# A change to a kernel

A Trainium2 kernel in raw Bass. Each change is traced through the code before it is run; then its result is given, and at the end why.

## The inputs

From the reference program:

~~~python
kernel_name = 'mk_adaln_attn_ffn_d1_seqx_r8_363b51'
~~~

The reference program's inputs, by name, type and shape:

~~~text
x: float32 [128, 32, 256]
itok_B_1_198: int32 [128]
itok_B_0_6: int32 [128]
L0_cond_weights: float32 [200, 32, 32]
L0_attn_W_qkv: float32 [8192, 256]
L0_attn_W_z: float32 [4096, 256]
L0_attn_W_b: float32 [32, 256]
L0_attn_W_a: float32 [32, 256]
L0_attn_conv_w: float32 [8192, 1, 4]
L0_attn_dt_bias: float32 [32]
L0_attn_A_log: float32 [32]
L0_attn_norm_w: float32 [128]
L0_attn_W_out: float32 [256, 4096]
L0_cond2_W: float32 [256, 256]
L0_cond2_A: float32 [8, 16, 256]
L0_cond2_Bm: float32 [8, 256, 16]
L0_cond2_scalings: float32 [8]
L0_ffn_W1: float32 [1024, 256]
L0_ffn_W2: float32 [256, 1024]
L0_ffn_W3: float32 [1024, 256]
~~~

## The kernel

This version passes the check below. Parts that the changes do not touch are left out, as marked.

~~~python
from contextlib import ExitStack
import numpy as np
import concourse.bass as bass
from concourse import mybir
F32 = mybir.dt.float32
F32R = mybir.dt.float32r
I32 = mybir.dt.int32
U32 = mybir.dt.uint32
ALU = mybir.AluOpType
ACT = mybir.ActivationFunctionType
P = 128
B, T, HID = 128, 32, 256
NTOK = B * T
QB = P // T
NQUAD = NTOK // P
CH = 512
NCH = NTOK // CH
QC = CH // P
BC = CH // T
KH = HID // P
NKH, NVH, HD, TAPS = 16, 32, 128, 4
NV = NVH // NKH
NSETS = 200
RW = 2 * T + 2
NAD, RANK = 8, 16
FF = 1024
FT = FF // P
NU = NV * NCH
def build_program(nc, x, itok_set, itok_ad, cond_w, w_qk, w_vz, w_o, w_ab, gate_col, norm_w,
                  lora_w, lora_a, lora_b, scal_col, ad_col, w1, w3, w2, had, ident_in, out):
    with ExitStack() as ctx:
        def sb(name, shape, dt=F32):
            return ctx.enter_context(nc.sbuf_tensor(name, shape, dt))
        def sem(name):
            return ctx.enter_context(nc.semaphore(name))
        gathered_d = nc.dram_tensor("gathered_d", [B, T * T], F32, kind="Internal").ap()
        prods_d = nc.dram_tensor("prods_d", [NKH, B, T, RW], F32, kind="Internal").ap()
        mix_d = nc.dram_tensor("mix_d", [NKH, B, NV, T, T], F32, kind="Internal").ap()
        gates_d = nc.dram_tensor("gates_d", [2 * NVH, NTOK], F32, kind="Internal").ap()
        cums_d = nc.dram_tensor("cums_d", [B, NVH, T], F32, kind="Internal").ap()
# ... lines 41 to 57 left out
        wqk_in = sb("wqk_in", [P, 4 * P + 8])
        wqk_hi = sb("wqk_hi", [P, 4, P], F32R)
        wqk_lo = sb("wqk_lo", [P, 4, P], F32R)
        taps_qk = sb("taps_qk", [P, 2, TAPS])
        wvz_in = sb("wvz_in", [P, 8 * P + 8])
        wvz_hi = sb("wvz_hi", [P, 8, P], F32R)
        wvz_lo = sb("wvz_lo", [P, 8, P], F32R)
        taps_v = sb("taps_v", [P, NV, TAPS])
        wo_in = sb("wo_in", [P, NV * HID])
        wo = sb("wo", [P, NV, HID])
        nw = sb("nw", [P, 1])
        conv = sb("conv", [P, 2, CH])
        qkT = sb("qkT", [P, 2, 2, CH])
        sqq = sb("sqq", [P, CH])
        rows = sb("rows", [P, 2, QC, RW])
        vT = sb("vT", [P, CH])
        vtok = sb("vtok", [P, CH])
        gateT = sb("gateT", [P, CH])
        yT = sb("yT", [P, 2, CH])
        ysq = sb("ysq", [P, CH])
        ms = sb("ms", [P, 2, QC])
        rstd = sb("rstd", [P, 2, QC])
        small = sb("small", [P, 8])
        idx = sb("idx", [P, 2], I32)
        def bank(name, n=1):
            return ctx.enter_context(nc.psum_tensor(name, [P, 512 * n], F32))
        psA, psB, psT, psO, psR, psS = (bank(n) for n in ("psA", "psB", "psT", "psO", "psR", "psS"))
        psW = bank("psW", 2)
        psRv = psR[:, 0:QC * RW].rearrange("p (q c) -> p q c", c=RW)
        psWv = psW[:, :].rearrange("p (q o) -> p q o", o=HID)
        ld_x, ld_idx, ld_gath, st_gath, ld_cw, ld_const, ld_gates = map(sem, (
            "ld_x", "ld_idx", "ld_gath", "st_gath", "ld_cw", "ld_const", "ld_gates"))
        ld_xs = [sem("ld_xs_even"), sem("ld_xs_odd")]
        st_prods = [sem("st_prods_even"), sem("st_prods_odd")]
        zero_cw, cond_mm, cond_hi, cond_lo, gate_mm, gate_ev, wab_split = map(sem, (
            "zero_cw", "cond_mm", "cond_hi", "cond_lo", "gate_mm", "gate_ev", "wab_split"))
        g_act, g_dve, g_sum, st_gates, st_cums, consts_set, zero_mix = map(sem, (
            "g_act", "g_dve", "g_sum", "st_gates", "st_cums", "consts_set", "zero_mix"))
        ld_wqk, ld_wvz, ld_wo, wqk_used, wvz_used, wqk_ready, wvz_ready = map(sem, (
            "ld_wqk", "ld_wvz", "ld_wo", "wqk_used", "wvz_used", "wqk_ready", "wvz_ready"))
        q_mm, k_mm, q_tap, k_tap, q_conv, k_conv, q_ready, k_ready, qk_chain = map(sem, (
            "q_mm", "k_mm", "q_tap", "k_tap", "q_conv", "k_conv", "q_ready", "k_ready", "qk_chain"))
        q_sq, prod_mm, rows_ev, ld_prods = map(sem, ("q_sq", "prod_mm", "rows_ev", "ld_prods"))
        ld_gk, diff_ready, dec_ready, solve_chain, mix_ready, st_mix, ld_mix = map(sem, (
            "ld_gk", "diff_ready", "dec_ready", "solve_chain", "mix_ready", "st_mix", "ld_mix"))
        v_mm, z_mm, v_tap, v_chain, v_conv, v_ready, v_tr, v_tok, z_ready = map(sem, (
            "v_mm", "z_mm", "v_tap", "v_chain", "v_conv", "v_ready", "v_tr", "v_tok", "z_ready"))
        o_mm, y_ready, y_sq, out_mm, ms_ready, rstd_ready, acc_done = map(sem, (
            "o_mm", "y_ready", "y_sq", "out_mm", "ms_ready", "rstd_ready", "acc_done"))
        ld_ffn, had_mm, had_ev, had_add, x1_tr, x1_ev, xa_mm, xa_ev, h_mm, h_ev = map(sem, (
            "ld_ffn", "had_mm", "had_ev", "had_add", "x1_tr", "x1_ev", "xa_mm", "xa_ev", "h_mm", "h_ev"))
        up_mm, lin_mm, up_act, hid_ready, ff_mm, ff_add, st_out, msk = map(sem, (
            "up_mm", "lin_mm", "up_act", "hid_ready", "ff_mm", "ff_add", "st_out", "msk"))
        cw_blk = solve[:, 0:NQUAD * P].rearrange("p (q d) -> p q d", d=P)
        xs = solve[:, 4096:4096 + 2 * QC * HID].rearrange("p (b q h) -> p b q h", b=2, q=QC)
        gath = mixbuf[:, 0:T * T]
        cw = mixbuf[:, 1024:1024 + NQUAD * T].rearrange("p (q d) -> p q d", d=T)
        graw = mixbuf[0:2 * NVH, 4096:4096 + NTOK]
        gtmp = mixbuf[0:2 * NVH, 0:NTOK]
        wab_in = wvz_in[:, 0:KH * P].rearrange("p (k n) -> p k n", n=P)
# ... lines 118 to 131 left out
        xa_m = solve[:, 5120:5632]
        up_s = [vT, vtok]
        maskb = sqq[:, 0:B]
        adi = gateT[:, 0:B].bitcast(I32)
        outs = yT[:, :, :].rearrange("p b n -> p (b n)").rearrange("p (q o) -> p q o", o=HID)
        waits_stood = sem("waits_stood")
        def start_at_one(eng, *sems):
            for s in sems:
                eng.sem_inc(s, 1)
        def alone(eng):
            eng.sem_inc(waits_stood, 1)
        block = ctx.enter_context(nc.Block())
        @block.sync
        def _(sp):
# ... lines 146 to 173 left out
            def gate_rows(kk):
                sp.dma_start(gk[:, 0], cums_v[kk]).then_inc(ld_gk, 16)
                sp.dma_start(gk[:, 1], beta_v[kk]).then_inc(ld_gk, 16)
            def products(kk, w0):
                for c in range(NCH):
                    sp.wait_ge(rows_ev, w0 + c + 1 + 1)
                    sp.dma_start(prods_d[kk].rearrange("(c q b) t w -> c (b t) q w", q=QC, b=QB)[c],
                                 rows[:, c % 2]).then_inc(st_prods[c % 2], 16)
                for p in range(2):
                    sp.wait_ge(st_prods[p], (w0 + NCH) * 8 + 16)
            def load_prods(kk):
                sp.dma_start(solve[:, 0:T * RW],
                             prods_d[kk].rearrange("b t w -> b (t w)")).then_inc(ld_prods, 16)
            def store_mix(kk):
                sp.wait_ge(mix_ready, kk + 1)
                sp.dma_start(mix_d[kk].rearrange("b v s t -> b (v s t)"),
                             solve[:, X0:X0 + NV * T * T]).then_inc(st_mix, 16)
            def load_mix(kk):
                sp.wait_ge(st_mix, (kk + 1) * 16)
                src = mix_d[kk].rearrange("(q b) v s t -> b v s q t", b=QB)
                for b in range(QB):
                    for v in range(NV):
                        sp.dma_start(mixT[32 * b:32 * b + 32, v, :, 32 * b:32 * b + 32],
                                     src[b, v]).then_inc(ld_mix, 16)
# ... lines 198 to 207 left out
            load_mix(0)
            with sp.Fori(0, NKH - 1) as i:
                sp.wait_ge(mix_ready, i + 1)
                gate_rows(i + 1)
# ... lines 212 to 231 left out
            outq = out.rearrange("(c q b) t h -> c (b t) q h", q=QC, b=QB)
            with sp.Fori(0, NCH) as c:
                sp.wait_ge(ff_add, c + 1)
                sp.dma_start(outq[c], outs).then_inc(st_out, 16)
            sp.wait_ge(st_out, 16 * NCH)
        @block.gpsimd
        def _(pool):
            pool.wait_ge(ld_idx, 16)
            pool.indirect_dma_start(gath, None, cond_w,
                                    bass.IndirectOffsetOnAxis(ap=idx[:, 0:1].bitcast(U32), axis=0)).then_inc(ld_gath, 16)
            pool.memset(cw_blk, 0.0).then_inc(zero_cw, 1)
            pool.memset(ones[:, :], 1.0)
            pool.memset(half[:, :], -0.5)
            pool.memset(rows[:, :, :, :], 0.0).then_inc(consts_set, 1)
            def split(hi, lo, full, ready, n_hi):
                pool.tensor_copy(hi, full).then_inc(solve_chain, 1)
                pool.wait_ge(solve_chain, n_hi)
                pool.tensor_tensor(lo, full, hi.bitcast(F32), ALU.subtract).then_inc(ready, 1)
# ... lines 250 to 253 left out
            STEPS = T - 1
            def qk_weights(n, ch):
                pool.wait_ge(ld_wqk, (n + 1) * 16)
                alone(pool)
                pool.tensor_copy(taps_qk[:, :, :], wqk_in[:, 4 * P:4 * P + 8].rearrange("p (a b) -> p a b", a=2))
                split(wqk_hi[:, :, :], wqk_lo[:, :, :],
                      wqk_in[:, 0:4 * P].rearrange("p (a b) -> p a b", a=4), wqk_ready, ch + 1)
            def vz_weights(n, ch):
                pool.wait_ge(ld_wvz, (n + 1) * 16)
                pool.wait_ge(ld_wo, (n + 1) * 16)
                alone(pool)
                pool.tensor_copy(taps_v[:, :, :], wvz_in[:, 8 * P:8 * P + 8].rearrange("p (a b) -> p a b", a=2))
                pool.tensor_scalar(wo[:, :, :], wo_in[:, :].rearrange("p (v o) -> p v o", v=NV),
                                   nw[:, 0:1], None, ALU.mult)
                split(wvz_hi[:, :, :], wvz_lo[:, :, :],
                      wvz_in[:, 0:8 * P].rearrange("p (a b) -> p a b", a=8), wvz_ready, ch + 1)
# ... lines 270 to 280 left out
            def differences(kk):
                pool.wait_ge(ld_gk, (kk + 1) * 32)
                for v in range(NV):
                    g = gk[:, 0, v, :]
                    pool.tensor_tensor(dec[:, v], g.unsqueeze(1).broadcast_to([P, T, T]),
                                       g.unsqueeze(2).broadcast_to([P, T, T]), ALU.subtract).then_inc(solve_chain, 1)
            def clamp(kk, base):
                pool.wait_ge(solve_chain, base + 2)
                alone(pool)
                pool.tensor_scalar(dec[:, :, :, :], dec[:, :, :, :], 0.0, None, ALU.min).then_inc(diff_ready, 1)
            def solve_parts(kk, base):
                done = [base]
                def link(ins):
                    ins.then_inc(solve_chain, 1)
                    done[0] += 1
                def after():
                    pool.wait_ge(solve_chain, done[0])
                def norms():
# ... lines 299 to 301 left out
                    diag = flat[:, 0:(T - 1) * (RW + 1) + 1:RW + 1]
                    pool.tensor_scalar(inv_norm[:, 0, :], diag, 1e-24, None, ALU.max)
                    link(pool.tensor_scalar(inv_norm[:, 1, :], prods[:, :, 2 * T], 1e-24, None, ALU.max))
                    after()
                    iv = inv_norm[:, :, :].rearrange("p a t -> p (a t)")
                    link(pool.tensor_tensor(iv, iv, half[:, :], ALU.pow))
                    after()
                    link(pool.tensor_tensor(prods[:, :, 0:2 * T], prods[:, :, 0:2 * T],
                                            inv_norm[:, 0, :].unsqueeze(2).broadcast_to([P, T, 2 * T]), ALU.mult))
                def scale():
                    after()
                    row = inv_norm[:, :, :].rearrange("p a t -> p (a t)")
                    link(pool.tensor_tensor(prods[:, :, 0:2 * T], prods[:, :, 0:2 * T],
                                            row.unsqueeze(1).broadcast_to([P, T, 2 * T]), ALU.mult))
                    after()
                    alone(pool)
                    link(pool.affine_select(out=prods[:, :, T:2 * T], in_=prods[:, :, T:2 * T], compare_op=ALU.is_ge,
                                            fill=0.0, base=0, pattern=[[-1, T], [1, T]], channel_multiplier=0))
                def decays():
                    after()
                    pool.wait_ge(dec_ready, kk + 1)
                    if_first_store(kk)
                    link(pool.tensor_tensor(mix[:, :, :, :], dec[:, :, :, :],
                                            prods[:, :, T:2 * T].unsqueeze(1).broadcast_to([P, NV, T, T]), ALU.mult))
                    after()
                    link(pool.tensor_tensor(dec[:, :, :, :], dec[:, :, :, :],
                                            prods[:, :, 0:T].unsqueeze(1).broadcast_to([P, NV, T, T]), ALU.mult))
                    after()
                    link(pool.tensor_tensor(dec[:, :, :, :], dec[:, :, :, :],
                                            gk[:, 1].unsqueeze(2).broadcast_to([P, NV, T, T]), ALU.mult))
                def step(r):
                    n = T - r
                    tmp = step_tmp[:, 0:NV * r * n].rearrange("p (v s t) -> p v s t", v=NV, s=r)
                    after()
                    link(pool.tensor_tensor(tmp, dec[:, :, 0:r, r].unsqueeze(3).broadcast_to([P, NV, r, n]),
                                            mix[:, :, r, r:T].unsqueeze(2).broadcast_to([P, NV, r, n]), ALU.mult))
                    after()
                    link(pool.tensor_tensor(mix[:, :, 0:r, r:T], mix[:, :, 0:r, r:T], tmp, ALU.subtract))
                def last():
                    after()
                    pool.tensor_tensor(mix[:, :, :, :], mix[:, :, :, :],
                                       gk[:, 1].unsqueeze(3).broadcast_to([P, NV, T, T]),
                                       ALU.mult).then_inc(mix_ready, 1)
                def if_first_store(kk_):
                    if not isinstance(kk_, int):
                        pool.wait_ge(st_mix, kk_ * 16)
                return [norms, scale, decays] + [lambda r=r: step(r) for r in range(T - 1, 0, -1)] + [last]
            N_PARTS = 3 + 2 + 3 + 2 * STEPS
            def rstd_of(u, par):
                pool.wait_ge(ms_ready, u + 1)
                pool.tensor_tensor(rstd[:, par, :], ms[:, par, :], half[:, 0:QC], ALU.pow).then_inc(rstd_ready, 1)
            base = 2
            differences(0)
# ... lines 355 to 357 left out
            base = base + 2 + N_PARTS
            pool.wait_ge(prod_mm, NCH)
            pool.wait_ge(k_conv, NCH)
            qk_weights(1, base)
            base += 1
            EACH = 1 + 2 + N_PARTS + 1
            with pool.Fori(0, NKH - 1) as i:
                b0 = base + i * EACH
                vz_gate(pool, i, out_mm, v_conv, NU, gate_mm)
# ... lines 367 to 370 left out
                for j in range(NU):
                    rstd_of(i * NU + j, j % 2)
                    for part in parts[len(parts) * j // NU:len(parts) * (j + 1) // NU]:
                        part()
                pool.wait_ge(prod_mm, (i + 2) * NCH)
                pool.wait_ge(k_conv, (i + 2) * NCH)
                qk_weights(i + 2, b0 + 3 + N_PARTS)
            vz_gate(pool, NKH - 1, out_mm, v_conv, NU, gate_mm)
            vz_weights(NKH - 1, base + (NKH - 1) * EACH)
            for j in range(NU):
                rstd_of((NKH - 1) * NU + j, j % 2)
        @block.tensor
        def _(pe):
            start_at_one(pe, v_tr, o_mm, out_mm)
            def three(ps, hi, lo, k0, cols):
                n = 0
                for k in range(KH):
                    for w, m in ((hi, xhi), (lo, xhi), (hi, xlo)):
                        mm = pe.matmul(ps, w[:, k0 + k, :], m[:, k, cols], start=(n == 0), stop=(n == 3 * KH - 1))
                        n += 1
                return mm
            pe.wait_ge(zero_cw, 2)
            for g in range(NCH):
                pe.wait_ge(ld_xs[g % 2], 16 * (g // 2 + 1))
                if g:
                    pe.wait_ge(cond_hi, g)
                    pe.wait_ge(cond_lo, g)
                for k in range(KH):
                    for q in range(QC):
                        mm = pe.matmul((psA, psB)[k][:, q * P:(q + 1) * P], xs[:, g % 2, q, k * P:(k + 1) * P],
                                       cw_blk[:, g * QC + q, :], start=True, stop=True)
                mm.then_inc(cond_mm, 1)
            pe.wait_ge(wab_split, 1)
            pe.wait_ge(cond_lo, NCH)
            pe.wait_ge(cond_hi, NCH)
            with pe.Fori(0, NCH // 2) as g2:
                for p, ps in ((0, psT), (1, psO)):
                    g = g2 * 2 + p
                    n = 0
                    pe.wait_ge(gate_ev, g2 * 2 + p + 1)
                    three(ps[:, :], wvz_hi, wvz_lo, 0, bass.ds(g2 * (2 * CH) + p * CH, CH)).then_inc(gate_mm, 1)
            def q_proj(w, c):
                pe.wait_ge(q_conv, w + 0) if not isinstance(w, int) or w > 0 else None
                three(psA[:, :], wqk_hi, wqk_lo, 0, bass.ds(c, CH)).then_inc(q_mm, 1)
            def k_proj(w, c):
                pe.wait_ge(k_conv, w + 0) if not isinstance(w, int) or w > 0 else None
                three(psB[:, :], wqk_hi, wqk_lo, KH, bass.ds(c, CH)).then_inc(k_mm, 1)
            def prods_of(w, par, first):
                pe.wait_ge(q_ready, w + 1)
                pe.wait_ge(k_ready, w + 1)
                if not first:
                    pe.wait_ge(rows_ev, w + 1)
                for q in range(QC):
                    for b in range(QB):
                        t0 = q * P + b * T
                        pe.matmul(psRv[b * T:(b + 1) * T, q, 0:2 * T], qkT[:, par, 0, t0:t0 + T],
                                  qkT[:, par, :, t0:t0 + T], start=True, stop=True)
                pe.wait_ge(q_sq, w + 1)
                for q in range(QC):
                    mm = pe.matmul(psRv[:, q, 2 * T:2 * T + 1], sqq[:, q * P:(q + 1) * P], ones[:, 0:1],
                                   start=True, stop=True)
                mm.then_inc(prod_mm, 1)
            def stage1(w0, first):
                if first:
                    q_proj(0, 0)
                    k_proj(0, 0)
                else:
                    q_proj(w0, 0)
                    k_proj(w0, 0)
                with pe.Fori(0, NCH // 2 - 1) as c2:
                    for p in range(2):
                        w = c2 * 2 + (w0 + p)
                        q_proj(w + 1, c2 * (2 * CH) + (p + 1) * CH)
                        k_proj(w + 1, c2 * (2 * CH) + (p + 1) * CH)
                        prods_of(w, p, False)
                q_proj(w0 + (NCH - 1), (NCH - 1) * CH)
                k_proj(w0 + (NCH - 1), (NCH - 1) * CH)
                prods_of(w0 + (NCH - 2), 0, False)
                prods_of(w0 + (NCH - 1), 1, False)
            def v_proj(u, v, c):
                pe.wait_ge(v_conv, u + 1)
                three(psA[:, :], wvz_hi, wvz_lo, 4 * v, bass.ds(c, CH)).then_inc(v_mm, 1)
            def z_proj(u, v, c):
                pe.wait_ge(z_ready, u + 1)
                three(psB[:, :], wvz_hi, wvz_lo, 4 * v + 2, bass.ds(c, CH)).then_inc(z_mm, 1)
            def turn_v(u):
                pe.wait_ge(v_ready, u + 1 + 1)
                pe.wait_ge(v_tok, u + 1)
                for q in range(QC):
                    mm = pe.transpose(psT[:, q * P:(q + 1) * P], vT[:, q * P:(q + 1) * P], ident[:, :])
                mm.then_inc(v_tr, 1)
            def apply_mix(u, v, c):
                pe.wait_ge(v_tok, u + 1 + 1)
                pe.wait_ge(y_ready, u + 1)
                for q in range(QC):
                    mm = pe.matmul(psO[:, q * P:(q + 1) * P], vtok[:, q * P:(q + 1) * P],
                                   mixbuf[:, bass.ds(v * (NQUAD * P) + c + q * P, P)], start=True, stop=True)
                mm.then_inc(o_mm, 1)
            def out_proj(u, v, par):
                pe.wait_ge(y_sq, u + 1)
                pe.wait_ge(acc_done, u + 1)
                for q in range(QC):
                    pe.matmul(psS[:, q:q + 1], ysq[:, q * P:(q + 1) * P], ones[:, 0:1], start=True, stop=True)
                for q in range(QC):
                    mm = pe.matmul(psWv[:, q, :], yT[:, par, q * P:(q + 1) * P], wo[:, v, :], start=True, stop=True)
                mm.then_inc(out_mm, 1)
            def stage2(i):
                u0 = i * NU
# ... lines 479 to 481 left out
                def slot(u, c, k, head, last):
                    if not last:
                        v_proj(u + 1, (k + 1) % 2, c + (CH if k % 2 else 0))
                    turn_v(u)
                    z_proj(u, k % 2, c)
                    apply_mix(u, k % 2, c)
                    if not head:
                        out_proj(u - 1, (k + 1) % 2, (k + 1) % 2)
                slot(u0, 0, 0, True, False)
                slot(u0 + 1, 0, 1, False, False)
                with pe.Fori(1, NCH - 1) as c:
                    for k in range(2):
                        slot(u0 + c * 2 + k, c * CH, k, False, False)
                slot(u0 + (NU - 2), (NCH - 1) * CH, 0, False, False)
                slot(u0 + (NU - 1), (NCH - 1) * CH, 1, False, True)
                out_proj(u0 + (NU - 1), 1, 1)
            pe.wait_ge(wqk_ready, 1)
            stage1(0, True)
            with pe.Fori(0, NKH - 1) as i:
                pe.wait_ge(wqk_ready, i + 2)
                stage1(i * NCH + NCH, False)
                stage2(i)
            stage2(NKH - 1)
            pe.wait_ge(ld_ffn, 16 * 10)
            for j in range(FT):
                if j >= 2:
                    pe.wait_ge(had_ev, j - 1)
                pe.matmul((psA, psB)[j % 2][:, 0:HID], hads, w2a[:, j, :], start=True, stop=True).then_inc(had_mm, 1)
            pe.wait_ge(had_add, 4)
            for c in range(NCH):
                n0 = c * CH
                pe.wait_ge(acc_done, NKH * NU + 1)
                if c:
                    pe.wait_ge(h_mm, c)
                for k in range(KH):
                    if k or c:
                        pe.wait_ge(x1_ev, KH * c + k)
                    for q in range(QC):
                        mm = pe.transpose(psT[:, q * P:(q + 1) * P], acc[:, c * QC + q, k * P:(k + 1) * P], ident[:, :])
                    mm.then_inc(x1_tr, 1)
                pe.wait_ge(x1_ev, KH * (c + 1))
                if c:
                    pe.wait_ge(xa_ev, c)
                for k in range(KH):
                    mm = pe.matmul(psO[:, :], las[:, k, :], x1T[:, k, :], start=(k == 0), stop=(k == KH - 1))
                mm.then_inc(xa_mm, 1)
                pe.wait_ge(xa_ev, c + 1)
                if c:
                    pe.wait_ge(up_act, FT * c)
                    pe.wait_ge(hid_ready, FT * c)
                for o in range(KH):
                    ps = (psA, psB)[o]
                    for k in range(KH):
                        pe.matmul(ps[:, :], lws[:, k, o * P:(o + 1) * P], x1T[:, k, :], start=(k == 0), stop=False)
                    mm = pe.matmul(ps[:, :], lbs[:, o * P:(o + 1) * P], xa_m, start=False, stop=True)
                mm.then_inc(h_mm, 1)
                pe.wait_ge(h_ev, 2 * (c + 1))
                for m in range(FT):
                    a, bb = ((psA, psB), (psR, psS))[m % 2]
                    n = c * FT + m
                    if m >= 2:
                        pe.wait_ge(hid_ready, n - 1)
                    for ps, w, s in ((a, w1s, up_mm), (bb, w3s, lin_mm)):
                        for k in range(KH):
                            mm = pe.matmul(ps[:, :], w[:, k, m * P:(m + 1) * P], hT[:, k, :], start=(k == 0), stop=(k == KH - 1))
                        mm.then_inc(s, 1)
                pe.wait_ge(hid_ready, FT * (c + 1))
                if c:
                    pe.wait_ge(ff_add, c)
                for q in range(QC):
                    for m in range(FT):
                        mm = pe.matmul(psWv[:, q, :], hidT[:, m, q * P:(q + 1) * P], w2h[:, m, :],
                                       start=(m == 0), stop=(m == FT - 1))
                mm.then_inc(ff_mm, 1)
        @block.scalar
        def _(act):
            start_at_one(act, z_ready, v_tok, v_ready, rows_ev)
            for g in range(NCH):
                act.wait_ge(cond_mm, g + 1)
                act.activation(xhi[:, 0, g * CH:(g + 1) * CH], psA[:, :], ACT.Copy)
                act.activation(xhi[:, 1, g * CH:(g + 1) * CH], psB[:, :], ACT.Copy).then_inc(cond_hi, 1)
            act.sem_inc(gate_ev, 2) if False else None
            act.wait_ge(ld_cw, 16)
            for g in range(NCH):
                if g == 0:
                    act.activation(small[0:1, 6:7], small[0:1, 0:1], ACT.Copy).then_inc(gate_ev, 1)
                act.wait_ge(gate_mm, g + 1) if g else None
                ps = (psT, psO)[g % 2]
                if g == 0:
                    act.activation(small[0:1, 5:6], small[0:1, 0:1], ACT.Copy).then_inc(gate_ev, 1)
                    act.wait_ge(gate_mm, 1)
                act.activation(graw[:, g * CH:(g + 1) * CH], ps[0:2 * NVH, :], ACT.Copy).then_inc(gate_ev, 1)
            a_rows = graw[0:NVH]
            b_rows = graw[NVH:2 * NVH]
            act.wait_ge(gate_ev, NCH + 2)
            act.activation(b_rows, b_rows, ACT.Sigmoid).then_inc(g_act, 1)
            act.activation(small[0:NVH, 4:5], small[0:NVH, 1:2], ACT.Exp).then_inc(g_act, 1)
            act.wait_ge(g_dve, 1)
            act.activation(gtmp[0:NVH], gtmp[0:NVH], ACT.Exp, scale=-1.0).then_inc(g_act, 1)
            act.wait_ge(g_act, 3)
            act.activation(gtmp[0:NVH], gtmp[0:NVH], ACT.Ln, bias=1.0).then_inc(g_act, 1)
            def silu_qk(w, par, first):
                for a, ps, mm, tap in ((0, psA, q_mm, q_tap), (1, psB, k_mm, k_tap)):
                    act.wait_ge(mm, w + 1)
                    if not first:
                        act.wait_ge((q_ready, k_ready)[a], w)
                    act.activation(conv[:, a, :], ps[:, :], ACT.Copy, scale=taps_qk[:, a, TAPS - 1:TAPS]).then_inc(tap, 1)
                for a, cv, rd in ((0, q_conv, q_ready), (1, k_conv, k_ready)):
                    act.wait_ge(cv, w + 1)
                    act.activation(qkT[:, par, 1 - a, :], conv[:, a, :], ACT.Silu).then_inc(rd, 1)
                act.wait_ge(q_ready, w + 1)
                if not first:
                    act.wait_ge(prod_mm, w)
                act.activation(sqq[:, :], qkT[:, par, 1, :], ACT.Square).then_inc(q_sq, 1)
            def rows_out(w, par, first):
                act.wait_ge(prod_mm, w + 1)
                if not first:
                    act.wait_ge(st_prods[par], (w - par) * 8 + 16)
                act.activation(rows[:, par, :, 0:2 * T + 1], psRv[:, :, 0:2 * T + 1], ACT.Copy).then_inc(rows_ev, 1)
            def stage1(w0, first):
                silu_qk(w0, 0, first)
                silu_qk(w0 + 1, 1, False)
                rows_out(w0, 0, first)
                with act.Fori(1, NCH // 2) as c2:
                    for p in range(2):
                        w = c2 * 2 + (w0 + p)
                        silu_qk(w, p, False)
                        rows_out(w - 1, 1 - p, False)
                rows_out(w0 + (NCH - 1), 1, False)
            def tap_v(u, v):
                act.wait_ge(v_mm, u + 1)
                act.wait_ge(v_ready, u + 1)
                act.activation(conv[:, 0, :], psA[:, :], ACT.Copy, scale=taps_v[:, v, TAPS - 1:TAPS]).then_inc(v_tap, 1)
            def silu_v(u):
                act.wait_ge(v_conv, u + 1 + 1)
                act.wait_ge(v_tr, u + 1)
                act.activation(vT[:, :], conv[:, 0, :], ACT.Silu).then_inc(v_ready, 1)
            def stage2(i):
                u0 = i * NU
                act.wait_ge(wvz_ready, i + 1)
                tap_v(u0, 0)
                silu_v(u0)
                def slot(u, k, last):
                    act.wait_ge(v_tr, u + 1 + 1)
                    act.wait_ge(o_mm, u + 1)
                    act.activation(vtok[:, :], psT[:, :], ACT.Copy).then_inc(v_tok, 1)
                    if not last:
                        tap_v(u + 1, 1 - k)
                    act.wait_ge(z_mm, u + 1)
                    act.wait_ge(y_ready, u + 1)
                    act.activation(gateT[:, :], psB[:, :], ACT.Silu).then_inc(z_ready, 1)
                    if not last:
                        silu_v(u + 1)
                    act.wait_ge(y_ready, u + 1 + 1)
                    act.wait_ge(out_mm, u + 1)
                    act.activation(ysq[:, :], yT[:, k, :], ACT.Square).then_inc(y_sq, 1)
                with act.Fori(0, NCH - 1) as c:
                    for k in range(2):
                        slot(u0 + c * 2 + k, k, False)
                slot(u0 + (NU - 2), 0, False)
                slot(u0 + (NU - 1), 1, True)
            def decay_exp(kk):
                act.wait_ge(diff_ready, kk + 1)
                act.activation(dec[:, :, :, :], dec[:, :, :, :], ACT.Exp).then_inc(dec_ready, 1)
# ... lines 646 to 648 left out
            decay_exp(0)
            with act.Fori(0, NKH - 1) as i:
                stage1(i * NCH + NCH, False)
                decay_exp(i + 1)
                stage2(i)
            stage2(NKH - 1)
            for c in range(NCH):
                for o in range(KH):
                    act.wait_ge(h_mm, c + 1)
                    if c:
                        act.wait_ge(lin_mm, FT * c)
                    act.activation(hT[:, o, :], (psA, psB)[o][:, :], ACT.Copy).then_inc(h_ev, 1)
                for m in range(FT):
                    n = c * FT + m
                    act.wait_ge(up_mm, n + 1)
                    if n >= 2:
                        act.wait_ge(hid_ready, n - 1)
                    act.activation(up_s[m % 2][:, :], (psA, psR)[m % 2][:, :], ACT.Silu).then_inc(up_act, 1)
        @block.vector
        def _(dve):
            start_at_one(dve, v_conv, y_ready, acc_done)
            dve.wait_ge(zero_cw, 1)
            dve.wait_ge(ld_cw, 16)
            for b in range(QB):
                last = dve.tensor_copy(cw_blk[32 * b:32 * b + 32, :, 32 * b:32 * b + 32], cw[32 * b:32 * b + 32, :, :])
            last.then_inc(zero_cw, 1)
            for g in range(NCH):
                dve.wait_ge(cond_hi, g + 1)
                for k in range(KH):
                    cols = slice(g * CH, (g + 1) * CH)
                    last = dve.tensor_tensor(xlo[:, k, cols], (psA, psB)[k][:, :], xhi[:, k, cols].bitcast(F32), ALU.subtract)
                last.then_inc(cond_lo, 1)
            a_rows = graw[0:NVH]
            dve.wait_ge(ld_const, 16 * 4)
            dve.wait_ge(gate_ev, NCH + 2)
            dve.tensor_scalar(a_rows, a_rows, small[0:NVH, 0:1], None, ALU.add).then_inc(v_chain, 1)
            dve.wait_ge(v_chain, 1)
            dve.scalar_tensor_tensor(gtmp[0:NVH], a_rows, -1.0, a_rows, ALU.mult, ALU.max).then_inc(g_dve, 1)
            dve.wait_ge(g_act, 4)
            dve.scalar_tensor_tensor(a_rows, a_rows, 0.0, gtmp[0:NVH], ALU.max, ALU.add).then_inc(g_dve, 1)
            dve.wait_ge(g_dve, 2)
            dve.tensor_scalar(a_rows, a_rows, small[0:NVH, 4:5], -1.0, ALU.mult, ALU.mult).then_inc(g_dve, 1)
            dve.wait_ge(g_dve, 3)
            dve.tensor_copy(small[0:1, 6:7], ones[0:1, 0:1]).then_inc(g_dve, 1)
            def tap(dst, ps, w, j):
                d = dst.rearrange("p (b t) -> p b t", t=T)[:, :, j:T]
                s = ps[:, :].rearrange("p (b t) -> p b t", t=T)[:, :, 0:T - j]
                return dve.scalar_tensor_tensor(d, s, w[:, TAPS - 1 - j:TAPS - j], d, ALU.mult, ALU.add)
            def conv_qk(w):
                dve.wait_ge(q_tap, w + 1)
                tap(conv[:, 0, :], psA, taps_qk[:, 0, :], 1).then_inc(qk_chain, 1)
                dve.wait_ge(k_tap, w + 1)
                tap(conv[:, 1, :], psB, taps_qk[:, 1, :], 1).then_inc(qk_chain, 1)
                for n in range(2):
                    for a, ps in ((0, psA), (1, psB)):
                        dve.wait_ge(qk_chain, w * 4 + (2 * n + a + 1 if n == 0 else 3 + a))
                        ins = tap(conv[:, a, :], ps, taps_qk[:, a, :], 2 + n)
                        ins.then_inc(qk_chain if n == 0 else (q_conv, k_conv)[a], 1)
            def stage1(w0):
                with dve.Fori(0, NCH) as c:
                    conv_qk(c + w0)
            def conv_v(u, v):
                dve.wait_ge(v_tap, u + 1)
                for j in (1, 2, 3):
                    if j > 1:
                        dve.wait_ge(v_chain, u * 2 + j)
                    ins = tap(conv[:, 0, :], psA, taps_v[:, v, :], j)
                    ins.then_inc(v_chain if j < 3 else v_conv, 1)
            def gate_y(u, par, head):
                dve.wait_ge(o_mm, u + 1 + 1)
                dve.wait_ge(z_ready, u + 1 + 1)
                if not head:
                    dve.wait_ge(out_mm, u - 1 + 1)
                dve.tensor_tensor(yT[:, par, :], psO[:, :], gateT[:, :], ALU.mult).then_inc(y_ready, 1)
            def add_out(u, par, quad):
                dve.wait_ge(out_mm, u + 1 + 1)
                dve.tensor_scalar(ms[:, par, :], psS[:, 0:QC], 1.0 / HD, 1e-6, ALU.mult, ALU.add).then_inc(ms_ready, 1)
                dve.wait_ge(rstd_ready, u + 1)
                for q in range(QC):
                    a = acc[:, bass.ds(quad + q, 1), :].rearrange("p q o -> p (q o)")
                    last = dve.scalar_tensor_tensor(a, psWv[:, q, :], rstd[:, par, q:q + 1], a, ALU.mult, ALU.add)
                last.then_inc(acc_done, 1)
            def stage2(i):
                u0 = i * NU
                dve.wait_ge(wvz_ready, i + 1)
                conv_v(u0, 0)
                def slot(u, k, quad, head, last):
                    if not last:
                        conv_v(u + 1, 1 - k)
                    gate_y(u, k, head)
                    if not head:
                        add_out(u - 1, 1 - k, quad)
                slot(u0, 0, 0, True, False)
                slot(u0 + 1, 1, 0, False, False)
                with dve.Fori(1, NCH - 1) as c:
                    slot(u0 + c * 2, 0, c * QC - QC, False, False)
                    slot(u0 + c * 2 + 1, 1, c * QC, False, False)
                slot(u0 + (NU - 2), 0, (NCH - 2) * QC, False, False)
                slot(u0 + (NU - 1), 1, (NCH - 1) * QC, False, True)
                add_out(u0 + (NU - 1), 1, (NCH - 1) * QC)
            dve.wait_ge(ld_x, 16)
            dve.wait_ge(wqk_ready, 1)
            stage1(0)
            with dve.Fori(0, NKH - 1) as i:
                dve.wait_ge(wqk_ready, i + 2)
                alone(dve)
# ... lines 755 to 757 left out
            def lin(j, a):
                return a[:, j, :]
            for j in range(FT):
                dve.wait_ge(had_mm, j + 1)
                dve.tensor_copy(w2b[:, j, :], (psA, psB)[j % 2][:, 0:HID]).then_inc(had_ev, 1)
            src, dst = w2b, w2a
            for n, h in enumerate((1, 2, 4)):
# ... lines 765 to 772 left out
            dve.wait_ge(had_add, 3)
            dve.tensor_scalar(w2h, src, 1.0 / np.sqrt(FF), None, ALU.mult).then_inc(had_add, 1)
            dve.wait_ge(ld_ffn, 16 * 10)
            dve.wait_ge(q_sq, NKH * NCH)
# ... lines 777 to 780 left out
            for c in range(NCH):
                for k in range(KH):
                    dve.wait_ge(x1_tr, KH * c + k + 1)
                    if c:
                        dve.wait_ge(h_mm, c)
                    dve.tensor_copy(x1T[:, k, :], psT[:, :]).then_inc(x1_ev, 1)
                dve.wait_ge(xa_mm, c + 1)
                dve.tensor_tensor(xa_m.rearrange("p (b t) -> p b t", t=T), psO[:, :].rearrange("p (b t) -> p b t", t=T),
                                  maskb[:, c * BC:(c + 1) * BC].unsqueeze(2).broadcast_to([P, BC, T]),
                                  ALU.mult).then_inc(xa_ev, 1)
                for m in range(FT):
# ... lines 792 to 794 left out
                    if c:
                        dve.wait_ge(ff_mm, c)
                    dve.tensor_tensor(hidT[:, m, :], (psB, psS)[m % 2][:, :], up_s[m % 2][:, :], ALU.mult).then_inc(hid_ready, 1)
                dve.wait_ge(ff_mm, c + 1)
                if c:
                    dve.wait_ge(st_out, 16 * c)
                dve.tensor_tensor(outs, psWv[:, :, :], acc[:, c * QC:(c + 1) * QC, :], ALU.add).then_inc(ff_add, 1)
def vz_gate(pool, i, out_mm, v_conv, nu, gate_mm):
    if isinstance(i, int) and i == 0:
        return
    pool.wait_ge(gate_mm, NCH)
    pool.wait_ge(out_mm, i * nu + 1)
    pool.wait_ge(v_conv, i * nu + 1)
def kernel(x, itok_B_1_198, itok_B_0_6, L0_cond_weights, L0_attn_W_qkv, L0_attn_W_z, L0_attn_W_b, L0_attn_W_a,
           L0_attn_conv_w, L0_attn_dt_bias, L0_attn_A_log, L0_attn_norm_w, L0_attn_W_out, L0_cond2_W, L0_cond2_A,
           L0_cond2_Bm, L0_cond2_scalings, L0_ffn_W1, L0_ffn_W2, L0_ffn_W3):
    import concourse.bacc as _bacc
    from concourse.bass_utils import run_bass_kernel_spmd as _run
    c = np.ascontiguousarray
    def tiles(w):
        return np.asarray(w).reshape(-1, HD, KH, P).transpose(0, 3, 2, 1)
    wqkv = tiles(L0_attn_W_qkv)
    wz = tiles(L0_attn_W_z)
    taps = np.asarray(L0_attn_conv_w).reshape(-1, HD, TAPS)
    kdim = NKH
    qk = np.concatenate([wqkv[0:kdim].reshape(NKH, P, -1), wqkv[kdim:2 * kdim].reshape(NKH, P, -1),
# ... lines 821 to 823 left out
    wzz = wz.reshape(NKH, NV, P, KH * HD)
    tv = taps[2 * kdim:].reshape(NKH, NV, HD, TAPS)
    vz = np.concatenate([wv[:, 0], wzz[:, 0], wv[:, 1], wzz[:, 1], tv[:, 0], tv[:, 1]], axis=2)
    wo = np.asarray(L0_attn_W_out).T.reshape(NKH, NV, HD, HID).transpose(0, 2, 1, 3).reshape(NKH, HD, NV * HID)
# ... lines 828 to 836 left out
    rows_of = lambda w, n: np.asarray(w).T.reshape(n, P, -1).transpose(1, 0, 2)
    ins = {
        "x": np.asarray(x),
        "itok_set": np.asarray(itok_B_1_198).reshape(B, 1),
# ... lines 841 to 851 left out
    }
    nc = _bacc.Bacc("TRN2", target_bir_lowering=False, num_devices=1)
    arrays, args = {}, []
    for name, a in ins.items():
        a = c(a)
        arrays[f"in_{name}"] = a
        args.append(nc.dram_tensor(f"in_{name}", a.shape, mybir.dt.from_np(a.dtype), kind="ExternalInput").ap())
    args.append(nc.dram_tensor("out_0", (B, T, HID), F32, kind="ExternalOutput").ap())
# ... lines 860 to 863 left out
~~~

## The check

Each version is built for the chip and then run in the instruction-level simulator with its race detector on. The run must end, and the outputs must be finite and agree with the reference within bounds. A version can fail by a data race, a semaphore race, a deadlock, NaN or inf, wrong values, a read of memory that it has not written, or a refusal by the build. The simulator fills memory that was never written with NaN and refuses most reads of bytes that still belong to an earlier tile. The race detector takes semaphore waits and drains, with what follows from them, as order. Queue order serves between TensorE's matmuls and transposes, except in the row-tile case below; on another engine it does not order a compute instruction's write after an earlier compute instruction's read, whatever the distance. It also counts as data races, when nothing orders them, two engines on one PSUM bank and 32-partition quadrant, reads included; two matmuls from different row tiles of one tiling mode into one bank and quadrant; and two Pool instructions in which different Q7 cores both read or both write the same 16 partitions, the cores being counted from each operand's start partition. A wait on an engine's compute instruction covers its earlier compute instructions. Most reads of SBUF or PSUM bytes last written under another tensor's name are refused, padding included.

## Change 1, to the kernel above

~~~diff
--- before.py
+++ after.py
@@ -85,6 +85,8 @@
         psW = bank("psW", 2)
         psRv = psR[:, 0:QC * RW].rearrange("p (q c) -> p q c", c=RW)
         psWv = psW[:, :].rearrange("p (q o) -> p q o", o=HID)
+        qk_banks = ((psA, psB), (psT, psO))
+        qk_conv = ((conv[:, 0, :], conv[:, 1, :]), (vtok[:, :], gateT[:, :]))
         ld_x, ld_idx, ld_gath, st_gath, ld_cw, ld_const, ld_gates = map(sem, (
             "ld_x", "ld_idx", "ld_gath", "st_gath", "ld_cw", "ld_const", "ld_gates"))
         ld_xs = [sem("ld_xs_even"), sem("ld_xs_odd")]
@@ -404,22 +406,21 @@
             pe.wait_ge(cond_lo, NCH)
             pe.wait_ge(cond_hi, NCH)
             with pe.Fori(0, NCH // 2) as g2:
-                for p, ps in ((0, psT), (1, psO)):
+                for p, ps in ((0, psR), (1, psS)):
                     g = g2 * 2 + p
                     n = 0
                     pe.wait_ge(gate_ev, g2 * 2 + p + 1)
                     three(ps[:, :], wvz_hi, wvz_lo, 0, bass.ds(g2 * (2 * CH) + p * CH, CH)).then_inc(gate_mm, 1)
-            def q_proj(w, c):
-                pe.wait_ge(q_conv, w + 0) if not isinstance(w, int) or w > 0 else None
-                three(psA[:, :], wqk_hi, wqk_lo, 0, bass.ds(c, CH)).then_inc(q_mm, 1)
-            def k_proj(w, c):
-                pe.wait_ge(k_conv, w + 0) if not isinstance(w, int) or w > 0 else None
-                three(psB[:, :], wqk_hi, wqk_lo, KH, bass.ds(c, CH)).then_inc(k_mm, 1)
-            def prods_of(w, par, first):
+            def qk_proj(w, par, c, first):
+                for a, bank_, conv_done, mm_done in ((0, qk_banks[par][0], q_conv, q_mm),
+                                                     (1, qk_banks[par][1], k_conv, k_mm)):
+                    if not first:
+                        pe.wait_ge(conv_done, w - 1)
+                    three(bank_[:, :], wqk_hi, wqk_lo, KH * a, bass.ds(c, CH)).then_inc(mm_done, 1)
+            def prods_of(w, par):
                 pe.wait_ge(q_ready, w + 1)
                 pe.wait_ge(k_ready, w + 1)
-                if not first:
-                    pe.wait_ge(rows_ev, w + 1)
+                pe.wait_ge(rows_ev, w + 1)
                 for q in range(QC):
                     for b in range(QB):
                         t0 = q * P + b * T
@@ -431,22 +432,15 @@
                                    start=True, stop=True)
                 mm.then_inc(prod_mm, 1)
             def stage1(w0, first):
-                if first:
-                    q_proj(0, 0)
-                    k_proj(0, 0)
-                else:
-                    q_proj(w0, 0)
-                    k_proj(w0, 0)
+                qk_proj(w0, 0, 0, first)
+                qk_proj(w0 + 1, 1, CH, first)
                 with pe.Fori(0, NCH // 2 - 1) as c2:
                     for p in range(2):
                         w = c2 * 2 + (w0 + p)
-                        q_proj(w + 1, c2 * (2 * CH) + (p + 1) * CH)
-                        k_proj(w + 1, c2 * (2 * CH) + (p + 1) * CH)
-                        prods_of(w, p, False)
-                q_proj(w0 + (NCH - 1), (NCH - 1) * CH)
-                k_proj(w0 + (NCH - 1), (NCH - 1) * CH)
-                prods_of(w0 + (NCH - 2), 0, False)
-                prods_of(w0 + (NCH - 1), 1, False)
+                        qk_proj(w + 2, p, c2 * (2 * CH) + (p + 2) * CH, False)
+                        prods_of(w, p)
+                for p in range(2):
+                    prods_of(w0 + (NCH - 2 + p), p)
             def v_proj(u, v, c):
                 pe.wait_ge(v_conv, u + 1)
                 three(psA[:, :], wvz_hi, wvz_lo, 4 * v, bass.ds(c, CH)).then_inc(v_mm, 1)
@@ -566,7 +560,7 @@
                 if g == 0:
                     act.activation(small[0:1, 6:7], small[0:1, 0:1], ACT.Copy).then_inc(gate_ev, 1)
                 act.wait_ge(gate_mm, g + 1) if g else None
-                ps = (psT, psO)[g % 2]
+                ps = (psR, psS)[g % 2]
                 if g == 0:
                     act.activation(small[0:1, 5:6], small[0:1, 0:1], ACT.Copy).then_inc(gate_ev, 1)
                     act.wait_ge(gate_mm, 1)
@@ -580,18 +574,21 @@
             act.activation(gtmp[0:NVH], gtmp[0:NVH], ACT.Exp, scale=-1.0).then_inc(g_act, 1)
             act.wait_ge(g_act, 3)
             act.activation(gtmp[0:NVH], gtmp[0:NVH], ACT.Ln, bias=1.0).then_inc(g_act, 1)
-            def silu_qk(w, par, first):
-                for a, ps, mm, tap in ((0, psA, q_mm, q_tap), (1, psB, k_mm, k_tap)):
+            def tap_qk(w, par, first=False):
+                for a, mm, tap, rd in ((0, q_mm, q_tap, q_ready), (1, k_mm, k_tap, k_ready)):
                     act.wait_ge(mm, w + 1)
                     if not first:
-                        act.wait_ge((q_ready, k_ready)[a], w)
-                    act.activation(conv[:, a, :], ps[:, :], ACT.Copy, scale=taps_qk[:, a, TAPS - 1:TAPS]).then_inc(tap, 1)
+                        act.wait_ge(rd, w - 1)
+                    act.activation(qk_conv[par][a], qk_banks[par][a][:, :], ACT.Copy,
+                                   scale=taps_qk[:, a, TAPS - 1:TAPS]).then_inc(tap, 1)
+            def silu_qk(w, par, first):
+                if not first:
+                    act.wait_ge(prod_mm, w - 1)
                 for a, cv, rd in ((0, q_conv, q_ready), (1, k_conv, k_ready)):
                     act.wait_ge(cv, w + 1)
-                    act.activation(qkT[:, par, 1 - a, :], conv[:, a, :], ACT.Silu).then_inc(rd, 1)
+                    act.activation(qkT[:, par, 1 - a, :], qk_conv[par][a], ACT.Silu).then_inc(rd, 1)
+            def square_q(w, par):
                 act.wait_ge(q_ready, w + 1)
-                if not first:
-                    act.wait_ge(prod_mm, w)
                 act.activation(sqq[:, :], qkT[:, par, 1, :], ACT.Square).then_inc(q_sq, 1)
             def rows_out(w, par, first):
                 act.wait_ge(prod_mm, w + 1)
@@ -599,14 +596,27 @@
                     act.wait_ge(st_prods[par], (w - par) * 8 + 16)
                 act.activation(rows[:, par, :, 0:2 * T + 1], psRv[:, :, 0:2 * T + 1], ACT.Copy).then_inc(rows_ev, 1)
             def stage1(w0, first):
+                tap_qk(w0, 0, first)
+                tap_qk(w0 + 1, 1, first)
                 silu_qk(w0, 0, first)
-                silu_qk(w0 + 1, 1, False)
+                square_q(w0, 0)
+                tap_qk(w0 + 2, 0)
+                silu_qk(w0 + 1, 1, first)
                 rows_out(w0, 0, first)
-                with act.Fori(1, NCH // 2) as c2:
+                square_q(w0 + 1, 1)
+                tap_qk(w0 + 3, 1)
+                with act.Fori(1, NCH // 2 - 1) as c2:
                     for p in range(2):
                         w = c2 * 2 + (w0 + p)
                         silu_qk(w, p, False)
                         rows_out(w - 1, 1 - p, False)
+                        square_q(w, p)
+                        tap_qk(w + 2, p)
+                for p in range(2):
+                    w = w0 + (NCH - 2 + p)
+                    silu_qk(w, p, False)
+                    rows_out(w - 1, 1 - p, False)
+                    square_q(w, p)
                 rows_out(w0 + (NCH - 1), 1, False)
             def tap_v(u, v):
                 act.wait_ge(v_mm, u + 1)
@@ -694,19 +704,20 @@
                 d = dst.rearrange("p (b t) -> p b t", t=T)[:, :, j:T]
                 s = ps[:, :].rearrange("p (b t) -> p b t", t=T)[:, :, 0:T - j]
                 return dve.scalar_tensor_tensor(d, s, w[:, TAPS - 1 - j:TAPS - j], d, ALU.mult, ALU.add)
-            def conv_qk(w):
-                dve.wait_ge(q_tap, w + 1)
-                tap(conv[:, 0, :], psA, taps_qk[:, 0, :], 1).then_inc(qk_chain, 1)
-                dve.wait_ge(k_tap, w + 1)
-                tap(conv[:, 1, :], psB, taps_qk[:, 1, :], 1).then_inc(qk_chain, 1)
-                for n in range(2):
-                    for a, ps in ((0, psA), (1, psB)):
-                        dve.wait_ge(qk_chain, w * 4 + (2 * n + a + 1 if n == 0 else 3 + a))
-                        ins = tap(conv[:, a, :], ps, taps_qk[:, a, :], 2 + n)
-                        ins.then_inc(qk_chain if n == 0 else (q_conv, k_conv)[a], 1)
+            def conv_qk(w, par):
+                banks, bufs = qk_banks[par], qk_conv[par]
+                for n in range(3):
+                    for a in range(2):
+                        if n == 0:
+                            dve.wait_ge((q_tap, k_tap)[a], w + 1)
+                        else:
+                            dve.wait_ge(qk_chain, w * 4 + (2 * n - 1 + a))
+                        tap(bufs[a], banks[a], taps_qk[:, a, :], n + 1).then_inc(
+                            qk_chain if n < 2 else (q_conv, k_conv)[a], 1)
             def stage1(w0):
-                with dve.Fori(0, NCH) as c:
-                    conv_qk(c + w0)
+                with dve.Fori(0, NCH // 2) as c2:
+                    for p in range(2):
+                        conv_qk(c2 * 2 + (w0 + p), p)
             def conv_v(u, v):
                 dve.wait_ge(v_tap, u + 1)
                 for j in (1, 2, 3):
~~~

### Trace

1. The diff, hunk by hunk.
 - Names: `qk_banks` = (psA, psB) for even chunks and (psT, psO) for odd ones. `qk_conv` = the two halves of `conv`, or (vtok, gateT).
 - PE gate loop: output moves from psT/psO to psR/psS.
 - PE projections: `q_proj`/`k_proj` become `qk_proj`, waiting for q_conv/k_conv >= w - 1. `prods_of` always waits on rows_ev.
 - PE `stage1`: two projections ahead, a loop over c2 = 0..2, then two `prods_of`.
 - ACT gate copy: reads psR/psS.
 - ACT `silu_qk` is split into `tap_qk`, `silu_qk` and `square_q`. The q_ready/k_ready wait becomes w - 1, the prod_mm wait becomes w - 1 and moves, and sqq loses its own prod_mm wait.
 - ACT `stage1`: new order.
 - DVE `conv_qk` takes a parity; its `stage1` runs four double trips.

2. Gates on psR/psS. PE waits `gate_ev, g2 * 2 + p + 1`. ACT gives two increments up front, then one per copy, so g=2 waits for 3, the copy of g=0 out of psR. The next writer of psR is `prods_of(0)`. Its rows_ev wait of 1 is met at once by `start_at_one`, so does anything hold it behind the gate copy of g=6? It also waits `q_ready, w + 1`, incremented by a Silu queued on ACT after every gate copy, and a wait on an engine's compute instruction covers its earlier compute instructions. psS is next written in `out_proj`, later still. psT and psO have no earlier printed use, so `qk_proj(1)` may write them without a wait.

3. Projection indices. With w0=0 the prologue does w=0 at column 0 and w=1 at 512. c2=0 gives w+2 = 2, 3 at 1024, 1536; c2=2, p=1 gives w+2 = 7 at 2048 + 1536 = 3584, the last chunk. `prods_of` covers 0..5 in the loop and 6, 7 after it. Parity p equals chunk parity, since w0 is a multiple of 8.

4. Bank reuse inside a stage. `qk_proj(2)` rewrites psA after q_conv >= 1, so the last tap of conv 0 has read psA. The ACT tap of chunk 0 came before, through q_tap. psB does the same through k_conv. w=7 waits for 6, which is conv 5, the previous odd chunk. For w0=8 the waits are 7 (conv 6, psA) and 8 (conv 7, psT). The lag of two matches two bank sets.

5. Bank reuse across stages: psT and psO now pass between stage2(i-1) and the next stage1.
 - Into stage1: psT is last read by the vtok copy, and PE's `apply_mix` waited `v_tok, u + 1 + 1`. psO is last read by `gate_y`; the last `out_proj` waited `y_sq, u + 1`, and ACT squared only after `y_ready, u + 1 + 1`. psA and psB were read before that same y_ready, psB through z_ready.
 - Out of stage1: PE's `prods_of(w0+7, 1)` waits q_ready and k_ready at w0+8. ACT gave these after q_conv and k_conv, so all DVE reads of psT and psO are finished. Every stage2 matmul is queued later on PE.
 The Trainium skill's PSUM page makes any two engines on one bank and quadrant a collision, reads included. These chains keep PE, ACT and DVE apart on each bank: inside stage 1 DVE starts on a bank after the ACT tap of that bank, and ACT returns only after a later q_mm or k_mm.

6. vtok and gateT as conv buffers. Is ACT's write at w0+1 after the old readers? vtok's reader is `apply_mix` on PE, earlier than the q_mm that `tap_qk` waits for. gateT's reader is `gate_y`, whose y_ready ACT itself waited for. Both are written whole by the ACT Copy before DVE accumulates, under their own names.
 Back in stage2, ACT rewrites vtok after `v_tr, u + 1 + 1` and gateT after `z_mm, u + 1`. Both matmul groups stand behind PE's last q_ready/k_ready waits, so ACT's own earlier Silu reads are ordered by semaphore, not by queue. conv[:, 0] goes the same way through v_mm; the first v_proj is in the unprinted part of PE `stage2`, which PE runs after stage1. In the other direction, `turn_v` waited for v_ready before the next q_mm.
 `adi` lies in gateT and its load is unprinted; `stage2(NKH - 1)` still uses gateT after the last stage1, so this change adds no later use.

7. ACT rewriting conv inside a stage. `tap_qk(2)` waits `q_ready >= 1`: Silu 0 has read conv half 0. `tap_qk(7)` waits for 6, which is Silu 5, the previous odd one. The k half uses k_ready alike.

8. qkT. `silu_qk(2)` writes parity 0 after prod_mm >= 1, so `prods_of(0)` is done. `square_q(0)` also read that slice, on ACT; `prods_of(0)` waited `q_sq, w + 1`, so prod_mm covers it. At w0=8 and 9 the waits are 7 and 8, again chunk w-2. The first head skips them for w=0, 1 only.

9. The removed wait: sqq is rewritten by `square_q(w)` while the PE norm matmuls of w-1 read it. Is there still a prod_mm >= w? In the prologue `rows_out(w0)` precedes `square_q(w0+1)`. In the loop and tail `rows_out(w - 1, 1 - p, False)` precedes `square_q(w, p)` and waits `prod_mm, w`. For `square_q(8)` the closing `rows_out(7)` of the earlier stage waited for prod_mm >= 8. The wait has moved to an earlier instruction on the same queue and still stands in front.

10. psR with rows. `prods_of(w)` waits rows_ev >= w+1; ACT starts it at one, so w=1 needs `rows_out(0)`. rows parity and the st_prods waits have the same formula and the same sequence of w as before, and SP's rows_ev count is unchanged.

11. Deadlock walk.
 - PE: proj 0, proj 1, proj 2 (conv 0), prods 0, proj 3 (conv 1), prods 1, proj 4 (conv 2), ...
 - ACT: tap 0, tap 1, silu 0, square 0, tap 2, silu 1, rows 0, square 1, tap 3, silu 2, rows 1, square 2, tap 4, ...
 proj 2 needs only tap 0 and conv 0. prods 0 needs silu 0 and square 0, both ahead of tap 2, so rows 0 proceeds. prods 1 needs rows 0 and square 1, both ahead of tap 3; tap 3 needs proj 3, queued before prods 1 and needing only conv 1. rows 1 then finds prods 1. A middle trip, w=4: proj 6 needs conv 4, so tap 4, queued after square 2, which has run by then. Last trips: silu 6, rows 5, square 6, silu 7, rows 6, square 7, rows 7, with no tap left. ACT taps w0..w0+3 in the prologue and w0+4..w0+7 in c2 = 1, 2: eight in all. No cycle.

12. DVE chain. Waits are 4w+1, 4w+2 for n=1 and 4w+3, 4w+4 for n=2, against four increments per w; each is the preceding tap on the same buffer. Four trips of two make eight chunks. One engine increments qk_chain, so no rival increment exists.

13. Pool rewrites wqk and taps_qk after `prod_mm` and `k_conv` at (i+2)*8. The k_conv of the last chunk follows every ACT tap and DVE tap read, and prod_mm covers the projections. ACT reads new taps only after a q_mm that PE issued behind wqk_ready.

14. Legality and unseen callers. Each tap still has one PSUM input and one SBUF input starting at partition 0. No memory is allocated, and the eight banks are unchanged. The call of ACT `stage1(0, True)` and the DVE calls inside its head loop are unprinted; the printed signatures `stage1(w0, first)` and `stage1(w0)` are unchanged. Expressions such as w - 1 are like the existing `w - par`.

15. Weighing. No fault was found. The riskiest new access is the odd-chunk use of psT/psO with vtok/gateT across the stage2 boundary. It closes with `pe.wait_ge(y_sq, u + 1)` on the way in and `pe.wait_ge(k_ready, w + 1)` on the way out. The forecast is a pass.

Verdict before the run: it passes the check (chance of passing: 88 in 100).

### Result

The version passed the check.

## Why change 1 passed

A near version failed with a data race:

~~~text
PsumBankConflict: PSUM bank conflict (core 0): Activation READ(psT) and the earlier PE WRITE(psT) both use PSUM bank 2, partitions 0-31, and nothing orders them: the earlier instruction is PE instruction #125 and engine Activation is only synchronized with PE instructions through #106.
Prior Instruction I-1135 :  PE Matmult out=[dt.float32@psT_set:[[512, 128], [1, 512]]] in=[dt.float32r@xhi_set+512:[[8192, 128], [1, 512]], dt.float32r@wqk_hi_set:[[512, 128], [1, 128]]] start_tensor_calc=True stop_tensor_calc=False tile_size=(128, 128) tile_position=(0, 0) 
[cut]
~~~

From that version to this one:

~~~diff
--- before.py
+++ after.py
@@ -407,5 +407,5 @@
             pe.wait_ge(cond_hi, NCH)
             with pe.Fori(0, NCH // 2) as g2:
-                for p, ps in ((0, psT), (1, psO)):
+                for p, ps in ((0, psR), (1, psS)):
                     g = g2 * 2 + p
                     n = 0
@@ -561,5 +561,5 @@
                     act.activation(small[0:1, 6:7], small[0:1, 0:1], ACT.Copy).then_inc(gate_ev, 1)
                 act.wait_ge(gate_mm, g + 1) if g else None
-                ps = (psT, psO)[g % 2]
+                ps = (psR, psS)[g % 2]
                 if g == 0:
                     act.activation(small[0:1, 5:6], small[0:1, 0:1], ACT.Copy).then_inc(gate_ev, 1)
@@ -575,7 +575,9 @@
             act.wait_ge(g_act, 3)
             act.activation(gtmp[0:NVH], gtmp[0:NVH], ACT.Ln, bias=1.0).then_inc(g_act, 1)
-            def tap_qk(w, par):
-                for a, mm, tap in ((0, q_mm, q_tap), (1, k_mm, k_tap)):
+            def tap_qk(w, par, first=False):
+                for a, mm, tap, rd in ((0, q_mm, q_tap, q_ready), (1, k_mm, k_tap, k_ready)):
                     act.wait_ge(mm, w + 1)
+                    if not first:
+                        act.wait_ge(rd, w - 1)
                     act.activation(qk_conv[par][a], qk_banks[par][a][:, :], ACT.Copy,
                                    scale=taps_qk[:, a, TAPS - 1:TAPS]).then_inc(tap, 1)
@@ -595,6 +597,6 @@
                 act.activation(rows[:, par, :, 0:2 * T + 1], psRv[:, :, 0:2 * T + 1], ACT.Copy).then_inc(rows_ev, 1)
             def stage1(w0, first):
-                tap_qk(w0, 0)
-                tap_qk(w0 + 1, 1)
+                tap_qk(w0, 0, first)
+                tap_qk(w0 + 1, 1, first)
                 silu_qk(w0, 0, first)
                 square_q(w0, 0)
~~~

The easiest break is at the head of stage 1, where psT and psO become banks for odd chunks. In the near version the gate loop was the earlier user of that pair. Its last wait, for g=7, is `gate_ev` >= 8: two initial increments and the copies of g=0 to 5. Nothing makes PE wait for the copy of g=6 before `qk_proj(w0 + 1, 1, CH, first)`, which skips its conv waits.

The near version copied gates from `(psT, psO)[g % 2]`. The message's PE write is chunk 1's first q matmul: `xhi_set+512`, `wqk_hi_set`, into psT. Counting matmuls, 64 condition, 48 gate and 12 for chunk 0 make 124, so #125 is that matmul. #106 is 64 + 42, the end of gate g=6, so the Activation read is very likely the copy of g=6.

Now both sides use `(psR, psS)`. The next writer of psR is `prods_of(0)`, behind `pe.wait_ge(q_ready, w + 1)`, which ACT increments after all gate copies. The rule, two engines on one bank and quadrant with reads included, stands in the check, the message and the Trainium skill's PSUM page.

The added `act.wait_ge(rd, w - 1)` closes another likely gap, not run: the k-half tap overwriting `conv` without a wait on k's Silu.

On a chip. No chip run of this version is shown, and a pass in the simulator leaves that open.

The trace in hindsight. Step 2 decided it: it asked what holds `prods_of(0)` behind the gate copy of g=6 and closed it with q_ready, which is the near version's conflict moved to a protected bank. Step 7 closed the other repaired place, the conv buffer rewrite, with q_ready and k_ready at w - 1. The pass settles, in the simulator, the stage boundary doubts of steps 5 and 6 and the deadlock walk of step 11. Steps 6 and 14 touch left-out lines (the `adi` load, the first v_proj, the head calls of stage 1) and say so.

To carry over. When PSUM banks are handed to a second pipeline stage, check the last reads of their earlier user, here the prologue's final gate copies, against the first writes that skip their waits. When a tap is moved ahead on one queue, look for a semaphore wait on each half's last read.
